# A change to a kernel

A Trainium2 kernel in raw Bass. Each change is traced through the code before it is run; then its result is given, and at the end why.

## The inputs

From the reference program:

~~~python
kernel_name = 'mk_recurrent_d2_jaxref_r8_4c1522'
~~~

The reference program's inputs, by name, type and shape:

~~~text
L0_attn_x: float32 [8, 512, 256]
L0_attn_Wq: float32 [256, 256]
L0_attn_Wk: float32 [64, 256]
L0_attn_Wv: float32 [64, 256]
L0_attn_Wo: float32 [256, 256]
L0_ffn_W1: float32 [1024, 256]
L0_ffn_W2: float32 [256, 1024]
L0_ffn_W3: float32 [1024, 256]
L1_attn_Wq: float32 [256, 256]
L1_attn_Wk: float32 [256, 256]
L1_attn_Wv: float32 [256, 256]
L1_attn_Wo: float32 [256, 256]
L1_attn_lambda_q1: float32 [8]
L1_attn_lambda_k1: float32 [8]
L1_attn_lambda_q2: float32 [8]
L1_attn_lambda_k2: float32 [8]
L1_attn_subln_weight: float32 [16]
L1_ffn_gate_w: float32 [8, 256]
L1_ffn_gate_bias: float32 [8]
L1_ffn_shared_gw: float32 [704, 256]
L1_ffn_shared_dw: float32 [256, 352]
L1_ffn_up_w: float32 [8, 352, 256]
L1_ffn_down_w: float32 [8, 256, 176]
~~~

## The kernel

This version passes the check below. Parts that the changes do not touch are left out, as marked.

~~~python
import math
from contextlib import ExitStack
import concourse.bass as bass
from concourse import mybir
F32 = mybir.dt.float32
F32R = mybir.dt.float32r
BF16 = mybir.dt.bfloat16
I32 = mybir.dt.int32
ALU = mybir.AluOpType
ACT = mybir.ActivationFunctionType
AX = mybir.AxisListType
P = 128
T = 512
NT = T // P
C = 256
KC = C // P
B = 8
G4 = 4
UNITS = (4, 8)
U0 = (0, UNITS[0])
U_ALL = sum(UNITS)
DH = (16, 8)
DV = 16
NV = (4, 16)
ROWS = (48, 32)
EXP_SCALE = (1.0 / math.sqrt(16), 1.0 / math.sqrt(8))
HT = (8, 14)
J_ALL = sum(HT)
SHARED_T = 3
NE = 8
EH = 176
EPS = 1e-5
LAMBDA_INIT = 0.8 - 0.6 * math.exp(-0.3 * 12)
BIG = 3.0e38
QK_MAX = 1.0e18
RSQRT_MAGIC = 1597463007.0
MROW = P - 1
PACKS = 11
SCORE_PACKS = [(0, g, 1) for g in range(4)] + [(1, g, 1) for g in range(4)] + [(2, 0, 2), (2, 2, 2), (3, 0, 4)]
MAX_PACKS = [(3, g, 1) for g in range(4)] + [(2, g, 1) for g in range(4)] + [(1, 0, 2), (1, 2, 2), (0, 0, 4)]
PACKS_TO = (4, 8, 10, 11)
SLOPES = [float((2.0 ** -0.5) ** (h + 1)) for h in range(16)]
TILE_IN = {0: 0, 1: 2, 2: 4, 3: 6, 4: 13}
TILE_AFTER = {0: 1, 1: 3, 2: 5, 3: 7, 4: 14, 5: 15, 6: 16, 7: 17, 8: 18, 9: 19, 10: 20, 11: 21}
FRONT_TILES = (8, 9, 10, 11, 12)
UP_SLOTS = 3
RMS_STEPS = 17
PROJ = [
    [(True, 0, 128, 0), (False, 256, 64, 0), (True, 128, 128, 8)],
    [(True, 0, 128, 0), (False, 256, 128, 0), (True, 128, 128, 16), (False, 384, 128, 16)],
]
PASSES = ((0, 0), (0, 1), (1, 0))
UP_STEPS = KC * len(PASSES)
def layer_of(u):
    return 0 if u < UNITS[0] else 1
def last_of_layer(u):
    return u in (UNITS[0] - 1, U_ALL - 1)
def layer_tile(j):
    return (0, j) if j < HT[0] else (1, j - HT[0])
def gate_segments(n):
    r, out = P * n, []
    while r < P * n + P:
        e = r // EH
        m = min(EH * (e + 1), P * n + P) - r
        out.append((e, r - P * n, m))
        r += m
    return out
def gated_layers_kernel(nc, x_in, w0_qk, w0_v, w0_o, w_up, w0_down, w1_qk, w1_v, w1_o, w1_down,
                        w1_gate, gate_bias, lambdas, subln, c_ident, c_hadamard, c_dist, c_causal, out):
    with ExitStack() as ctx:
        def sb(name, shape, dt=F32):
            return ctx.enter_context(nc.sbuf_tensor(name, shape, dt))
        def sem(name):
            s = ctx.enter_context(nc.semaphore(name))
            body_sems.append(s)
            return s
        def clear_all():
            first, last = body_sems[0].num, body_sems[-1].num
            assert last - first + 1 == len(body_sems)
            nc.sync.sem_clear(range(first, last + 1))
        body_sems = []
        dram = lambda name, shape: nc.dram_tensor(name, shape, F32, kind="Internal").ap()
# ... lines 83 to 86 left out
        wqk = [sb("wqk0", [P, 2, KC, 320], F32R), sb("wqk1", [P, 2, KC, 512], F32R)]
# ... lines 88 to 102 left out
        upring = sb("upring", [P, UP_SLOTS, 2, 2, KC, P], F32R)
# ... lines 104 to 110 left out
        xnT = [sb("xnT0", [P, 2, KC, T], F32R), sb("xnT1", [P, 2, KC, T], F32R)]
# ... lines 112 to 130 left out
        bank = [ctx.enter_context(nc.psum_tensor(f"bank{i}", [P, 512], F32)) for i in range(8)]
        MX, SC, PV, MISC, FB = bank[0:2], bank[2:4], bank[4], bank[5], bank[6:8]
# ... lines 133 to 160 left out
        with nc.Block() as block:
            @block.sync
            def _(sp):
# ... lines 164 to 183 left out
                for s in range(n_ustage):
                    sp.wait_ge(s_uout[s], 16 * len(range(s, J_ALL, n_ustage)))
            @block.gpsimd
            def _(pool):
                for dst, src in ((dist[:], c_dist), (wo[0][:], w0_o), (wo[1][:], w1_o), (wdown[1][:], w1_down)):
                    nc.gpsimd.dma_start(dst, src).then_inc(s_big, 16)
                pool.wait_ge(s_zero, 1)
                for img in (q_img[1], k_img[1]):
                    nc.gpsimd.dma_start(img[:, 24:32, :], zero_t).then_inc(s_pad, 16)
                pool.wait_ge(s_pad, 32)
                nc.gpsimd.dma_start(k_img[1][3:32:4, 31, :], ones_row[0:8, :]).then_inc(s_ones, 16)
                pool.wait_ge(s_ones, 16)
                pool.wait_ge(s_big, 64)
# ... lines 197 to 256 left out
            def _(pe):
                pe.wait_ge(s_fw, 14)
                pe.wait_ge(s_small, 96)
                for t in range(HT[0]):
                    if t >= 4:
                        pe.wait_ge(s_hade, t - 3)
                    nc.tensor.matmul(bank[t % 4][:, 0:C], hadamard, tmp8[:, t, :], start=True, stop=True).then_inc(s_had, 1)
                pe.wait_ge(s_zero, 1)
                nc.tensor.matmul(PV[:], zero_t[:, 0, 0:P], zero_t[:, 0, :], start=True, stop=True)
        with nc.Block() as block:
            @block.sync
            def _(sp):
                for s in (0, 1):
                    sp.dma_start(kring[0][MROW:MROW + 1, s, :].bitcast(F32), ones_row[0:1, :]).then_inc(s_kones, 16)
                sp.wait_ge(s_kones, 32)
# ... lines 272 to 278 left out
        s_xn, s_xnTp, s_xnhi, s_xnlo = two("xn_ready"), two("xnT_in_psum"), two("xnT_high_ready"), two("xnT_low_ready")
        s_proj, s_pc = two("projection_in_psum"), two("projection_copied")
        s_phi, s_plo = two("projection_high_ready"), two("projection_low_ready")
        s_img = [[sem(f"image_written_{l}_{i}") for i in range(len(PROJ[l]))] for l in (0, 1)]
        s_vp, s_v = two("v_in_psum"), two("v_ready")
# ... lines 284 to 309 left out
        s_t = sem("tanh_ready")
        s_gu = sem("gate_half_used")
        s_h = sem("hidden_ready")
        s_hw = sem("hidden_weighted")
# ... lines 314 to 319 left out
        s_gx = sem("gated_ready")
        s_xr = sem("x_updated")
        s_out = sem("out_written")
        def stage(i, part):
            return slots[:, 2 * i + part, :]
        def wait_images(eng, l, tiles):
            for i in range(tiles):
                eng.wait_ge(s_img[l][i], 48)
        def mx(u):
            return (0, 0) if u == 0 else (1, u - 1)
        def load_x(sp, t0):
            sp.dma_start(xin[:], x_in[t0, :].rearrange("(t p) c -> p t c", p=P)).then_inc(s_x, 16)
        def write_images(sp, l, tiles):
            for i in tiles:
                is_q, _, m, h0 = PROJ[l][i]
                d = DH[l]
                img = (q_img if is_q else k_img)[l][h0:h0 + m // d]
                sp.wait_ge(s_phi[l], i + 1)
                sp.wait_ge(s_plo[l], i + 1)
                for t, part in enumerate((0, 0, 1) if is_q else (0, 1, 0)):
                    sp.dma_start(img[:, d * t:d * t + d, :], stage(i, part)[0:m, :]).then_inc(s_img[l][i], 16)
        def ring_load(sp, u):
# ... lines 342 to 351 left out
            else:
                wait_images(sp, 1, 2 if w < 4 else 4)
                for g in range(G4):
                    sp.dma_start(qring[1][32 * g:32 * g + 32, s, g, :].bitcast(F32), q_img[1][4 * w + g]).then_inc(done, 16)
                sp.dma_start(kring[1][:, s, :].bitcast(F32),
                             k_img[1][4 * w:4 * w + 4].rearrange("g r n -> (g r) n")).then_inc(done, 16)
        def wait_ring(eng, u):
            if u == 0:
                eng.wait_ge(s_ring[0], 32)
            elif u >= 2:
                eng.wait_ge(s_ringn[u % 2], 16 * sum(2 if layer_of(i) == 0 else 5 for i in range(2 + u % 2, u + 1, 2)))
        def max_row(sp, u):
            k, n = mx(u)
            sp.wait_ge(s_mc[k], n + 1)
            sp.dma_start(qring[layer_of(u)][MROW:MROW + 1, u % 2, :, :].rearrange("a g (t n) -> a (g t) n", t=NT)
                         .bitcast(F32), mneg[:].bitcast(F32)).then_inc(s_mrow[k], 16)
        def up_load(sp, j, done=None):
            if j >= UP_SLOTS:
                sp.wait_ge(s_u, j - UP_SLOTS + 1)
            sp.dma_start(upring[:, j % UP_SLOTS].rearrange("p a h k n -> p (a h k n)").bitcast(F32), up_img[j])\
                .then_inc(done or s_up[j % UP_SLOTS], 16)
        def product(out_ap, a, b, part_a, part_b, first=0, count=KC * len(PASSES)):
            steps = [(k, pa, pb) for k in range(KC) for pa, pb in PASSES]
            for n in range(first, first + count):
                k, pa, pb = steps[n]
                last = nc.tensor.matmul(out_ap, part_a(a, pa, k), part_b(b, pb, k), start=(n == 0),
                                        stop=(n == len(steps) - 1))
            return last
        def pe_turn(pe, l, half):
            pe.wait_ge(s_xn[l], half + 1)
            if half:
                pe.wait_ge(s_xnlo[l], KC)
            for k in range(KC):
                for tt in (2 * half, 2 * half + 1):
                    last = nc.tensor.transpose(MX[k][:, tt * P:(tt + 1) * P], xn[l][:, tt, k * P:(k + 1) * P], ident[:])
            last.then_inc(s_xnTp[l], 1)
        def pe_project(pe, l, i):
            _, c0, m, _ = PROJ[l][i]
            if l == 0 and i == 2:
                pe.wait_ge(s_pc[0], 1)
            bk = [[MX[0], MX[1], MX[0]], [SC[0], SC[1], MX[0], MX[1]]][l][i]
            product(bk[0:m, :], wqk[l], xnT[l], lambda w, p, k: w[:, p, k, c0:c0 + m],
                    lambda t, p, k: t[:, p, k, :]).then_inc(s_proj[l], 1)
        def pe_v(pe, l):
            w = DV * NV[l]
            if l == 0:
                pe.wait_ge(s_pc[0], 2)
            for tt in range(NT):
                o = MX[1][:, tt * w:(tt + 1) * w] if l == 0 else (PV, MISC)[tt // 2][:, (tt % 2) * w:(tt % 2 + 1) * w]
                last = product(o, xnT[l], wv[l], lambda t, p, k: t[:, p, k, tt * P:(tt + 1) * P],
                               lambda w_, p, k: w_[:, p, k, :])
            last.then_inc(s_vp[l], 1)
        def pe_max_pack(pe, u, i):
            l, s = layer_of(u), u % 2
            k, before = mx(u)
            n = PACKS * before + i
            qt, g0, heads = MAX_PACKS[i]
            w = P * (qt + 1)
            if n >= 2:
                pe.wait_ge(s_mr[k], n - 1)
            bk = MX[n % 2]
            for g in range(g0, g0 + heads):
                nc.tensor.matmul(bk[:, (g - g0) * w:(g - g0 + 1) * w], qring[l][0:MROW, s, g, qt * P:(qt + 1) * P],
                                 kring[l][0:MROW, s, 0:w], start=True, stop=True)
            diag = bk[:, 0:heads * w].rearrange("p (g n) -> p g n", g=heads)[:, :, qt * P:w]
            nc.tensor.matmul(diag, ident_bf[:], causal_bf[:, 0:heads, :], start=False, stop=True,
                             skip_group_check=True).then_inc(s_mp[k], 1)
        def pe_max_turn(pe, u):
            k, n = mx(u)
            pe.wait_ge(s_mr[k], PACKS * (n + 1))
            nc.tensor.transpose(MISC[0:G4 * NT, 0:P], nmax[:, u % 2].rearrange("p g t -> p (g t)"), ident[:])\
                .then_inc(s_mT[k], 1)
# ... lines 424 to 437 left out
        def pe_pv(pe, u, kt):
            l = layer_of(u)
            if l == 0:
                pe.wait_ge(s_pm, 2 * (4 * u + kt + 1))
                pe.wait_ge(s_pm2, 4 * u + kt + 1)
            else:
                pe.wait_ge(s_pm, 8 * U0[1] + 4 * (u - U0[1]) + kt + 1)
            if kt == 0 and u:
                pe.wait_ge(s_ot, u)
            for g in range(G4):
                hv = u if l == 0 else 2 * (u - U0[1]) + g // 2
                last = nc.tensor.matmul(PV[32 * g:32 * g + DV + 1, kt * P:T], v[l][:, kt, hv, :],
                                        probs[:, kt % 2, g, 0:T - P * kt], start=(kt == 0),
                                        stop=(kt == NT - 1), skip_group_check=True)
            last.then_inc(s_pv, 1)
        def pe_out_turn(pe, u):
            pe.wait_ge(s_ot, u + 1)
            if not last_of_layer(u):
                pe.wait_ge(s_mc[1], u + 1)
            else:
                pe.wait_ge(s_on, u)
            for tt in range(NT):
                last = nc.tensor.transpose(MISC[:, tt * P:(tt + 1) * P], ot[:, tt * P:(tt + 1) * P], ident[:])
            last.then_inc(s_oTp, 1)
        def pe_up(pe, j, half, first=0, count=UP_STEPS):
            l, _ = layer_tile(j)
            if first == 0:
                if j:
                    pe.wait_ge((s_gu, s_h)[half], j)
                if j == HT[0]:
                    pe.wait_ge(s_fo, half + 1)
                if half == 0 and j >= UP_SLOTS:
                    pe.wait_ge(s_up[j % UP_SLOTS], 16 * (j // UP_SLOTS))
            last = product(FB[half][:], upring, xnT[l], lambda w, p, k: w[:, j % UP_SLOTS, p, half, k, :],
                           lambda t, p, k: t[:, p, k, :], first, count)
            if first + count == UP_STEPS:
                last.then_inc((s_g, s_u)[half], 1)
        def pe_up_between(pe, j, i):
            for n in range(2 * UP_STEPS * i // PACKS, 2 * UP_STEPS * (i + 1) // PACKS):
                pe_up(pe, j, n // UP_STEPS, n % UP_STEPS, 1)
        def pe_down(pe, l, tt, part=None):
            js = range(HT[l]) if part is None else part
            if tt == 0:
                pe.wait_ge(s_h, (HT[0], J_ALL)[l])
                if l == 1:
                    pe.wait_ge(s_hw, HT[1] - SHARED_T)
            for j in js:
                last = nc.tensor.matmul(FB[tt // 2][:, (tt % 2) * C:(tt % 2 + 1) * C], hbuf[:, j, tt * P:(tt + 1) * P],
                                        wdown[l][:, j, :], start=(j == 0), stop=(j == HT[l] - 1))
            if tt % 2 and js[-1] == HT[l] - 1:
                last.then_inc(s_dn, 1)
        def pe_o_turn(pe, l):
            pe.wait_ge(s_on, (UNITS[0], U_ALL)[l])
            if l == 1:
                pe.wait_ge(s_rm, RMS_STEPS)
            for k in range(KC):
                for tt in range(NT):
                    last = nc.tensor.transpose((PV, MISC)[k][:, tt * P:(tt + 1) * P], o_sb[l][:, tt, k * P:(k + 1) * P],
                                               ident[:])
                last.then_inc(s_oTt, 1)
        def pe_attention_out(pe, l, half):
            pe.wait_ge(s_oTs, 2 * (l + 1))
            for tt in (2 * half, 2 * half + 1):
                for k in range(KC):
                    last = nc.tensor.matmul(SC[half][:, (tt % 2) * C:(tt % 2 + 1) * C], oT[:, k, tt * P:(tt + 1) * P],
                                            wo[l][:, k, :], start=(k == 0), stop=(k == KC - 1))
            last.then_inc(s_so, 1)
        def act_turn(act, l, half):
            for k in range(KC):
                act.wait_ge(s_xnTp[l], half + 1)
                nc.scalar.copy(xnT[l][:, 0, k, half * 256:half * 256 + 256],
                               MX[k][:, half * 256:half * 256 + 256]).then_inc(s_xnhi[l], 1)
        def act_project(act, l, i):
            m = PROJ[l][i][2]
            act.wait_ge(s_pc[l], i + 1)
            nc.scalar.copy(stage(i, 0)[0:m, :].bitcast(F32R), stage(i, 1)[0:m, :]).then_inc(s_phi[l], 1)
        def act_v(act, l):
            act.wait_ge(s_vp[l], 1)
            if l == 0:
                last = nc.scalar.copy(v[0][:, :, :, 0:DV], MX[1][:, 0:256].rearrange("p (t h d) -> p t h d", t=NT, h=4))
            else:
                for i in range(2):
                    last = nc.scalar.copy(v[1][:, 2 * i:2 * i + 2, :, 0:DV],
                                          (PV, MISC)[i][:].rearrange("p (t h d) -> p t h d", t=2, h=16))
            last.then_inc(s_v[l], 1)
        def act_strips(act, u):
            for g in range(G4):
                last = nc.scalar.activation(estrip[:, g, :], dist[:], ACT.Exp, scale=-SLOPES[4 * u + g])
                if u:
                    last.then_inc(s_es, 1)
        def act_max_copy(act, u):
            k, n = mx(u)
            act.wait_ge(s_mT[k], n + 1)
            if n:
                act.wait_ge(s_mrow[1], 16 * n)
            nc.scalar.copy(mneg[:], MISC[0:G4 * NT, 0:P]).then_inc(s_mc[k], 1)
        def act_exps(act, u, i):
            n = PACKS * u + i
            kt, g0, heads = SCORE_PACKS[i]
            w = T - P * kt
            act.wait_ge(s_sc, n + 1)
            if 4 * u + kt >= 2:
                act.wait_ge(s_pv, 4 * u + kt - 1)
            if u == U0[1] and i == 0:
                wait_images(act, 1, 4)
            nc.scalar.activation(probs[:, kt % 2, g0:g0 + heads, 0:w],
                                 SC[n % 2][:, 0:heads * w].rearrange("p (g n) -> p g n", g=heads),
                                 ACT.Exp, scale=EXP_SCALE[layer_of(u)]).then_inc(s_exp, 1)
        def act_tanh(act, j):
            act.wait_ge(s_g, j + 1)
            if j:
                act.wait_ge(s_gu, j)
            if j == HT[0]:
                act.wait_ge(s_fo, 2)
            nc.scalar.activation(tb[:], FB[0][:], ACT.Tanh, scale=0.5).then_inc(s_t, 1)
        def act_tanh_down(act, l, half):
            act.wait_ge(s_dn, 2 * l + half + 1)
            act.wait_ge(s_gu, (HT[0], J_ALL)[l])
            if half:
                act.wait_ge(s_fo, 2 * l + half)
            nc.scalar.activation(tb[:], FB[half][:], ACT.Tanh, scale=0.5).then_inc(s_t, 1)
        def act_pv_copy(act, u):
            act.wait_ge(s_pv, 4 * (u + 1))
            if u:
                act.wait_ge(s_oTp, u)
            nc.scalar.copy(ot[:], PV[:]).then_inc(s_ot, 1)
        def act_o_turn(act, l):
            for k in range(KC):
                act.wait_ge(s_oTt, 2 * l + k + 1)
                nc.scalar.copy(oT[:, k, :], (PV, MISC)[k][:]).then_inc(s_oTs, 1)
        def dve_norm(dve, l, half):
            src = (xin, x)[l]
            for tt in (2 * half, 2 * half + 1):
                nc.vector.bn_stats(stats[:, tt, :], src[:, tt, :]).then_inc(s_stat[l], 1)
            dve.wait_ge(s_stat[l], 2 * half + 2)
            for tt in (2 * half, 2 * half + 1):
                nc.vector.bn_aggr(mv[:, tt, :], stats[:, tt, :]).then_inc(s_aggr[l], 1)
            dve.wait_ge(s_rstd[l], half + 1)
            for tt in (2 * half, 2 * half + 1):
                last = nc.vector.tensor_scalar(xn[l][:, tt, :], src[:, tt, :], mv[:, tt, 0:1], rstd[:, tt:tt + 1],
                                               ALU.subtract, ALU.mult)
            last.then_inc(s_xn[l], 1)
        def pool_norm(pool, l, half):
            tts = slice(2 * half, 2 * half + 2)
            pool.wait_ge(s_aggr[l], 2 * half + 2)
            nc.gpsimd.tensor_scalar(rstd[:, tts], mv[:, tts, 1], EPS, None, ALU.add).then_inc(s_veps[l], 1)
            pool.wait_ge(s_veps[l], half + 1)
            nc.gpsimd.tensor_tensor(rstd[:, tts], rstd[:, tts], minus_half[:, 0:2], ALU.pow).then_inc(s_rstd[l], 1)
        def dve_turn(dve, l, half):
            for k in range(KC):
                dve.wait_ge(s_xnhi[l], 2 * half + k + 1)
                cols = slice(half * 256, half * 256 + 256)
                nc.vector.tensor_tensor(xnT[l][:, 1, k, cols], MX[k][:, cols], xnT[l][:, 0, k, cols].bitcast(F32),
                                        ALU.subtract).then_inc(s_xnlo[l], 1)
        def dve_project(dve, l, i):
            m = PROJ[l][i][2]
            bk = [[MX[0], MX[1], MX[0]], [SC[0], SC[1], MX[0], MX[1]]][l][i]
            dve.wait_ge(s_proj[l], i + 1)
            if l == 1:
                nc.vector.tensor_scalar(stage(i, 1)[0:m, :], bk[0:m, :], QK_MAX, -QK_MAX, ALU.min,
                                        ALU.max).then_inc(s_pc[1], 1)
            else:
                nc.vector.tensor_copy(stage(i, 1)[0:m, :], bk[0:m, :]).then_inc(s_pc[0], 1)
        def pool_project(pool, l, i):
            m = PROJ[l][i][2]
            pool.wait_ge(s_phi[l], i + 1)
            nc.gpsimd.tensor_tensor(stage(i, 1)[0:m, :].bitcast(F32R), stage(i, 1)[0:m, :], stage(i, 0)[0:m, :],
                                    ALU.subtract).then_inc(s_plo[l], 1)
        def dve_maxima(dve, u, i):
            qt, g0, heads = MAX_PACKS[i]
            w = P * (qt + 1)
            k, before = mx(u)
            n = PACKS * before + i
            dve.wait_ge(s_mp[k], n + 1)
            if i == 0 and before >= 2:
                dve.wait_ge(s_mT[1], before - 1)
            nc.vector.tensor_reduce(nmax[:, u % 2, g0:g0 + heads, qt],
                                    MX[n % 2][:, 0:heads * w].rearrange("p (g n) -> p g n", g=heads),
                                    AX.X, ALU.max, negate=True).then_inc(s_mr[k], 1)
        def dve_distances(dve, u, kt, g):
            w = T - P * kt
            dve.wait_ge(s_exp, PACKS * u + PACKS_TO[kt])
            if u:
                dve.wait_ge(s_es, u)
            pr = probs[:, kt % 2, g, 0:w]
            nc.vector.scalar_tensor_tensor(pr, pr, BIG, estrip[:, g, 0:w], ALU.min, ALU.mult).then_inc(s_pm, 1)
        def pool_distances(pool, u, kt):
            w = T - P * kt
            pool.wait_ge(s_exp, PACKS * u + PACKS_TO[kt])
            if u:
                pool.wait_ge(s_es, u)
            pr = probs[:, kt % 2, 2:4, :]
            nc.gpsimd.affine_select(pr[:, :, 0:P], pr[:, :, 0:P], [[0, 2], [1, P]], ALU.is_ge, 0.0, base=0,
                                    channel_multiplier=-1).then_inc(s_pc2, 1)
            pool.wait_ge(s_pc2, 4 * u + kt + 1)
            nc.gpsimd.tensor_tensor(pr[:, :, 0:w], pr[:, :, 0:w], estrip[:, 2:4, 0:w], ALU.mult).then_inc(s_pm2, 1)
        def dve_gate_half(dve, j):
            dve.wait_ge(s_t, j + 1 + (2 if j >= HT[0] else 0))
            nc.vector.scalar_tensor_tensor(hbuf[:, layer_tile(j)[1], :], tb[:], 1.0, FB[0][:], ALU.add,
                                           ALU.mult).then_inc(s_gu, 1)
        def dve_linear_half(dve, j):
            dve.wait_ge(s_u, j + 1)
            dve.wait_ge(s_gu, j + 1)
            h = hbuf[:, layer_tile(j)[1], :]
            nc.vector.scalar_tensor_tensor(h, h, 0.5, FB[1][:], ALU.mult, ALU.mult).then_inc(s_h, 1)
        def dve_down_half(dve, l, half):
            dve.wait_ge(s_t, (HT[0], J_ALL + 2)[l] + half + 1)
            nc.vector.scalar_tensor_tensor(fo[:, 2 * half:2 * half + 2, :].rearrange("p t c -> p (t c)"), tb[:], 1.0,
                                           FB[half][:], ALU.add, ALU.mult).then_inc(s_fo, 1)
        def dve_normalise(dve, u):
            l = layer_of(u)
            dve.wait_ge(s_oTp, u + 1)
            m = MISC[:].rearrange("p (a c) -> p a c", c=32)
            if u:
                dve.wait_ge(s_on, u)
            nc.vector.reciprocal(rden[:], m[:, :, DV]).then_inc(s_rd, 1)
            dve.wait_ge(s_rd, u + 1)
            if l == 0:
                o = o_sb[0][:, :, 64 * u:64 * u + 64].rearrange("p t (g d) -> p t g d", g=G4)
            else:
                w = u - U0[1]
                o = on[:, :, 4 * w:4 * w + 4, :]
            nc.vector.tensor_tensor(
                o, MISC[:].rearrange("p (t g c) -> p t g c", t=NT, g=G4)[:, :, :, 0:DV],
                rden[:].rearrange("p (t g) -> p t g", t=NT).unsqueeze(3).to_broadcast([P, NT, G4, DV]),
                ALU.mult).then_inc(s_on, 1)
# ... lines 664 to 687 left out
        def dve_rms(dve):
# ... lines 689 to 693 left out
            def step(instruction):
                nonlocal n
                n += 1
                instruction.then_inc(s_rm, 1)
                dve.wait_ge(s_rm, n)
            dve.wait_ge(s_on, U_ALL)
            step(nc.vector.scalar_tensor_tensor(o3, pair[:, :, 1, :], lam[:, 5:6], pair[:, :, 0, :], ALU.mult, ALU.add))
            dve.wait_ge(s_xnTp[0], 2)
# ... lines 702 to 713 left out
        def dve_update_x(dve, l, half):
            dve.wait_ge(s_so, 2 * l + half + 1)
            dve.wait_ge(s_fo, 2 * l + half + 1)
            tts = slice(2 * half, 2 * half + 2)
            f = fo[:, tts, :].rearrange("p t c -> p (t c)")
            nc.vector.scalar_tensor_tensor(f, SC[half][:], 0.5, f, ALU.mult, ALU.mult).then_inc(s_gx, 1)
            dve.wait_ge(s_gx, 2 * l + half + 1)
            nc.vector.tensor_tensor(x[:, tts, :], (xin, x)[l][:, tts, :], fo[:, tts, :], ALU.add).then_inc(s_xr, 1)
            dve.wait_ge(s_xr, 2 * l + half + 1)
        with nc.Block() as block:
            @block.sync
            def _(sp):
                load_x(sp, slice(0, T))
                for j in range(UP_SLOTS):
                    up_load(sp, j, s_uppre)
                write_images(sp, 0, range(3))
                ring_load(sp, 0)
                ring_load(sp, 1)
                max_row(sp, 0)
                wait_images(sp, 0, 3)
                sp.wait_ge(s_ring[1], 32)
                sp.wait_ge(s_uppre, 16 * UP_SLOTS)
                sp.wait_ge(s_mrow[0], 16)
            @block.tensor
            def _(pe):
                for half in (0, 1):
                    pe_turn(pe, 0, half)
                pe.wait_ge(s_xnlo[0], 2 * KC)
                for i in range(3):
                    pe_project(pe, 0, i)
                pe_v(pe, 0)
                wait_ring(pe, 0)
                pe.wait_ge(s_v[0], 1)
                for i in range(PACKS):
                    pe_max_pack(pe, 0, i)
                pe_max_turn(pe, 0)
            @block.scalar
            def _(act):
                for half in (0, 1):
                    act_turn(act, 0, half)
                for i in range(3):
                    act_project(act, 0, i)
                act_v(act, 0)
                act_strips(act, 0)
                act_max_copy(act, 0)
            @block.vector
            def _(dve):
                dve.wait_ge(s_x, 16)
                for half in (0, 1):
                    dve_norm(dve, 0, half)
                for half in (0, 1):
                    dve_turn(dve, 0, half)
                for i in range(3):
                    dve_project(dve, 0, i)
                for i in range(PACKS):
                    dve_maxima(dve, 0, i)
            @block.gpsimd
            def _(pool):
                for half in (0, 1):
                    pool_norm(pool, 0, half)
                for i in range(3):
                    pool_project(pool, 0, i)
# ... lines 776 to 778 left out
        with nc.Fori(0, B) as b:
            with nc.Block() as block:
                @block.sync
                def _(sp):
                    def rest_of_unit(u):
                        for j in (TILE_IN.get(u), TILE_AFTER.get(u)):
                            if j is not None and UP_SLOTS <= j + 2 < J_ALL:
                                up_load(sp, j + 2)
                        if not last_of_layer(u) and not last_of_layer(u + 1):
                            sp.wait_ge(s_sc, PACKS * (u + 1))
                            ring_load(sp, u + 2)
                        if not last_of_layer(u):
                            max_row(sp, u + 1)
# ... lines 792 to 803 left out
                    for u in range(UNITS[0], U_ALL):
                        rest_of_unit(u)
                    sp.wait_ge(s_u, J_ALL)
                    for j in range(UP_SLOTS):
                        sp.dma_start(upring[:, j].rearrange("p a h k n -> p (a h k n)").bitcast(F32), up_img[j])\
# ... lines 809 to 819 left out
                    sp.wait_ge(s_ring[1], 32)
                    sp.wait_ge(s_uppre, 16 * UP_SLOTS)
                    sp.wait_ge(s_mrow[0], 16)
                    sp.wait_ge(s_out, 32)
                @block.tensor
                def _(pe):
                    def unit(u):
                        more = not last_of_layer(u)
                        if more:
                            wait_ring(pe, u + 1)
                        for i in range(PACKS):
                            pe_score_pack(pe, u, i)
                            if more:
                                pe_max_pack(pe, u + 1, i)
                            if u in TILE_IN:
                                pe_up_between(pe, TILE_IN[u], i)
                            if i == 2 and u not in U0:
                                pe_out_turn(pe, u - 1)
                            if i == (7, 5)[layer_of(u)]:
                                pe_pv(pe, u, 0)
                            if u == U_ALL - 1 and i in (3, 7):
                                pe_turn(pe, 0, (3, 7).index(i))
                        pe_pv(pe, u, 1)
                        if more:
                            if u:
                                pe.wait_ge(s_on, u)
                            pe_max_turn(pe, u + 1)
                        pe_up(pe, TILE_AFTER[u], 0)
                        pe_pv(pe, u, 2)
                        pe_up(pe, TILE_AFTER[u], 1)
                        pe_pv(pe, u, 3)
                        if u == UNITS[0] - 1:
                            pe_out_turn(pe, u)
                    for u in range(UNITS[0]):
                        unit(u)
                    pe_down(pe, 0, 0)
                    pe_down(pe, 0, 1)
                    pe_o_turn(pe, 0)
                    pe_attention_out(pe, 0, 0)
                    pe_down(pe, 0, 2)
                    pe_down(pe, 0, 3)
                    pe_turn(pe, 1, 0)
                    pe_attention_out(pe, 0, 1)
                    pe_turn(pe, 1, 1)
                    pe.wait_ge(s_xnlo[1], 2 * KC)
                    pe_project(pe, 1, 0)
                    pe_project(pe, 1, 1)
                    pe_v(pe, 1)
                    pe_project(pe, 1, 2)
                    pe_project(pe, 1, 3)
                    pe.wait_ge(s_v[1], 1)
                    for tt in range(NT):
                        last = product(MISC[:, tt * NE:(tt + 1) * NE], xnT[1], wgate,
                                       lambda t, p, k: t[:, p, k, tt * P:(tt + 1) * P], lambda w, p, k: w[:, p, k, :])
                    last.then_inc(s_rp, 1)
                    for j in FRONT_TILES[:2]:
                        pe_up(pe, j, 0)
                        pe_up(pe, j, 1)
                    pe.wait_ge(s_rtk, 9)
                    for tt in range(NT):
                        last = nc.tensor.transpose(MISC[0:NE, tt * P:(tt + 1) * P], rt[:, 4, tt, :], ident[:])
                    last.then_inc(s_rT, 1)
                    pe.wait_ge(s_pc[1], 4)
                    wait_ring(pe, UNITS[0])
                    for i in range(PACKS):
                        pe_max_pack(pe, UNITS[0], i)
                        if i in (2, 4):
                            pe_up(pe, FRONT_TILES[2], (2, 4).index(i))
                        if i in (6, 8):
                            pe_up(pe, FRONT_TILES[3], (6, 8).index(i))
                    pe.wait_ge(s_rTc, 1)
                    pe_max_turn(pe, UNITS[0])
                    pe_up(pe, FRONT_TILES[4], 0)
                    pe_up(pe, FRONT_TILES[4], 1)
                    for u in range(UNITS[0], U_ALL):
                        unit(u)
                    pe.wait_ge(s_xnlo[0], 2 * KC)
                    for i in range(3):
                        pe_project(pe, 0, i)
                    pe_v(pe, 0)
                    pe_out_turn(pe, U_ALL - 1)
                    pe_down(pe, 1, 0)
                    pe_down(pe, 1, 1)
                    wait_ring(pe, 0)
                    pe.wait_ge(s_v[0], 1)
# ... lines 905 to 920 left out
                def _(act):
                    def unit(u):
                        for i in range(PACKS):
                            act_exps(act, u, i)
                            if i == 1 and u not in U0:
                                act_pv_copy(act, u - 1)
                            if i == 6 and u in TILE_IN:
                                act_tanh(act, TILE_IN[u])
                            if u == U_ALL - 1 and i in (5, 9):
                                act_turn(act, 0, (5, 9).index(i))
                        if not last_of_layer(u):
                            act_max_copy(act, u + 1)
                        act_tanh(act, TILE_AFTER[u])
                        if u < UNITS[0] - 1:
                            act.wait_ge(s_pm, 8 * u + 8)
                            act.wait_ge(s_pm2, 4 * u + 4)
                            act_strips(act, u + 1)
                        if last_of_layer(u):
                            act_pv_copy(act, u)
                    for u in range(UNITS[0]):
                        unit(u)
                    act_tanh_down(act, 0, 0)
                    act_o_turn(act, 0)
                    act_tanh_down(act, 0, 1)
                    act_turn(act, 1, 0)
                    act_turn(act, 1, 1)
                    act_project(act, 1, 0)
                    act_project(act, 1, 1)
                    act_v(act, 1)
                    act_project(act, 1, 2)
                    act_project(act, 1, 3)
                    act.wait_ge(s_rp, 1)
                    nc.scalar.activation(rt[:, 0].rearrange("p t e -> p (t e)"), MISC[:, 0:NT * NE], ACT.Tanh,
                                         scale=0.5).then_inc(s_rsg, 1)
                    for j in FRONT_TILES[:2]:
                        act_tanh(act, j)
                    act.wait_ge(s_rT, 1)
# ... lines 958 to 971 left out
                    act_tanh_down(act, 1, 1)
                    act.wait_ge(s_mrow[1], 16 * (U_ALL - 1))
                    act_max_copy(act, 0)
                @block.vector
                def _(dve):
                    def unit(u):
                        more = not last_of_layer(u)
                        for i in range(PACKS):
                            if more:
                                dve_maxima(dve, u + 1, i)
                            if layer_of(u) == 0 and i in (4, 5, 8, 9):
                                dve_distances(dve, u, (4, 8).index(i // 4 * 4), i % 2)
                            if i == 0 and u not in U0:
                                dve_linear_half(dve, TILE_AFTER[u - 1])
                            if i == 4 and u not in U0:
                                dve_normalise(dve, u - 1)
                            if u in TILE_IN and i == 7:
                                dve_gate_half(dve, TILE_IN[u])
                        if u in TILE_IN:
                            dve_linear_half(dve, TILE_IN[u])
                        if layer_of(u) == 0:
                            for kt in (2, 3):
                                for g in (0, 1):
                                    dve_distances(dve, u, kt, g)
                        dve_gate_half(dve, TILE_AFTER[u])
                        if last_of_layer(u):
                            dve_linear_half(dve, TILE_AFTER[u])
                            if u < U_ALL - 1:
                                dve_normalise(dve, u)
                    for u in range(UNITS[0]):
                        unit(u)
                    dve_down_half(dve, 0, 0)
                    dve_update_x(dve, 0, 0)
                    dve_norm(dve, 1, 0)
                    dve_down_half(dve, 0, 1)
                    dve_turn(dve, 1, 0)
                    dve_update_x(dve, 0, 1)
                    dve_norm(dve, 1, 1)
                    dve_turn(dve, 1, 1)
                    for i in range(4):
                        dve_project(dve, 1, i)
                    dve_gate_half(dve, FRONT_TILES[0])
                    dve_linear_half(dve, FRONT_TILES[0])
                    dve_router(dve)
                    dve_gate_half(dve, FRONT_TILES[1])
                    dve_linear_half(dve, FRONT_TILES[1])
                    for i in range(PACKS):
                        dve_maxima(dve, UNITS[0], i)
# ... lines 1020 to 1023 left out
                        if i == 8:
                            dve_gate_half(dve, FRONT_TILES[3])
                    dve_linear_half(dve, FRONT_TILES[3])
                    dve_gate_half(dve, FRONT_TILES[4])
                    dve_linear_half(dve, FRONT_TILES[4])
                    for u in range(UNITS[0], U_ALL - 1):
                        unit(u)
                    dve_linear_half(dve, TILE_AFTER[U_ALL - 2])
                    dve.wait_ge(s_x, 16)
                    for half in (0, 1):
                        dve_norm(dve, 0, half)
                    dve_normalise(dve, U_ALL - 2)
                    for half in (0, 1):
                        dve_turn(dve, 0, half)
                    dve_gate_half(dve, TILE_AFTER[U_ALL - 1])
                    dve_linear_half(dve, TILE_AFTER[U_ALL - 1])
                    for i in range(3):
                        dve_project(dve, 0, i)
                    dve_normalise(dve, U_ALL - 1)
                    dve_rms(dve)
                    dve_down_half(dve, 1, 0)
                    dve.wait_ge(s_mT[1], U_ALL - 2)
                    for i in range(PACKS):
                        dve_maxima(dve, 0, i)
# ... lines 1048 to 1052 left out
                def weigh(pool, j):
                    n = j - HT[0] - SHARED_T
                    if n < 0:
                        return
                    pool.wait_ge(s_h, j + 1)
                    pool.wait_ge(s_gr[n % 2], 16 * sum(len(gate_segments(m)) for m in range(n % 2, n + 1, 2)))
                    h = hbuf[:, j - HT[0], :]
                    nc.gpsimd.tensor_tensor(h, h, gring[:, n % 2, :], ALU.mult).then_inc(s_hw, 1)
                def gate_load(pool, j):
                    n = j - HT[0] - SHARED_T
                    if n < 0 or j >= J_ALL:
                        return
                    if n >= 2:
                        pool.wait_ge(s_hw, n - 1)
                    for e, r, m in gate_segments(n):
                        nc.gpsimd.dma_start(gring[r:r + m, n % 2, :],
                                            gate_img[e].partition_broadcast(m)).then_inc(s_gr[n % 2], 16)
                @block.gpsimd
                def _(pool):
# ... lines 1072 to 1080 left out
                    pool.wait_ge(s_rimg, 16)
                    first = HT[0] + SHARED_T
                    gate_load(pool, first)
                    gate_load(pool, first + 1)
                    for j in FRONT_TILES:
                        if j >= first:
                            weigh(pool, j)
                            gate_load(pool, j + 2)
                    for u in range(UNITS[0], U_ALL):
                        if u == U_ALL - 1:
                            for half in (0, 1):
                                pool_norm(pool, 0, half)
                        for kt in range(NT):
                            pool.wait_ge(s_exp, PACKS * u + PACKS_TO[kt])
                            pr = probs[:, kt % 2, :, 0:P]
                            nc.gpsimd.affine_select(pr, pr, [[0, G4], [1, P]], ALU.is_ge, 0.0, base=0,
                                                    channel_multiplier=-1).then_inc(s_pm, 1)
                            if kt == 0 and u - 1 in TILE_AFTER and u > UNITS[0]:
                                weigh(pool, TILE_AFTER[u - 1])
                                gate_load(pool, TILE_AFTER[u - 1] + 2)
                        if u in TILE_IN:
                            weigh(pool, TILE_IN[u])
                            gate_load(pool, TILE_IN[u] + 2)
                    weigh(pool, TILE_AFTER[U_ALL - 1])
                    for i in range(3):
                        pool_project(pool, 0, i)
# ... lines 1107 to 1110 left out
def kernel(**inputs):
# ... lines 1112 to 1115 left out
    def chunks(w):
        return np.ascontiguousarray(w.T.reshape(KC, P, -1).transpose(1, 0, 2))
    def up_tiles(gate, lin):
        both = np.stack([gate, lin]).reshape(2, -1, P, KC, P)
        return both.transpose(1, 4, 0, 3, 2).reshape(-1, P, 2 * KC * P)
    def down_tiles(w):
        return np.ascontiguousarray(w.T.reshape(-1, P, C).transpose(1, 0, 2))
# ... lines 1123 to 1156 left out
    args = [nc.dram_tensor("in_" + n, v.shape, mybir.dt.from_np(v.dtype), kind="ExternalInput").ap()
            for n, v in arrays.items()]
    out = nc.dram_tensor("out", (B * T, C), F32, kind="ExternalOutput").ap()
# ... lines 1160 to 1163 left out
~~~

## The check

Each version is built for the chip and then run in the instruction-level simulator with its race detector on. The run must end, and the outputs must be finite and agree with the reference within bounds. A version can fail by a data race, a semaphore race, a deadlock, NaN or inf, wrong values, a read of memory that it has not written, or a refusal by the build. The simulator fills memory that was never written with NaN and refuses most reads of bytes that still belong to an earlier tile.

## Change 1, to the kernel above

~~~diff
--- before.py
+++ after.py
@@ -40,8 +40,8 @@
 MAX_PACKS = [(3, g, 1) for g in range(4)] + [(2, g, 1) for g in range(4)] + [(1, 0, 2), (1, 2, 2), (0, 0, 4)]
 PACKS_TO = (4, 8, 10, 11)
 SLOPES = [float((2.0 ** -0.5) ** (h + 1)) for h in range(16)]
-TILE_IN = {0: 0, 1: 2, 2: 4, 3: 6, 4: 13}
-TILE_AFTER = {0: 1, 1: 3, 2: 5, 3: 7, 4: 14, 5: 15, 6: 16, 7: 17, 8: 18, 9: 19, 10: 20, 11: 21}
+TILE_IN = {0: 0, 1: 2, 2: 4, 3: 6, 11: 20}
+TILE_AFTER = {0: 1, 1: 3, 2: 5, 3: 7, 4: 13, 5: 14, 6: 15, 7: 16, 8: 17, 9: 18, 10: 19, 11: 21}
 FRONT_TILES = (8, 9, 10, 11, 12)
 UP_SLOTS = 3
 RMS_STEPS = 17
@@ -385,22 +385,28 @@
                 for tt in (2 * half, 2 * half + 1):
                     last = nc.tensor.transpose(MX[k][:, tt * P:(tt + 1) * P], xn[l][:, tt, k * P:(k + 1) * P], ident[:])
             last.then_inc(s_xnTp[l], 1)
-        def pe_project(pe, l, i):
+        def token_half(half):
+            return slice(0, T) if half is None else slice(half * T // 2, (half + 1) * T // 2)
+        def pe_project(pe, l, i, half=None):
             _, c0, m, _ = PROJ[l][i]
+            cols = token_half(half)
             if l == 0 and i == 2:
                 pe.wait_ge(s_pc[0], 1)
             bk = [[MX[0], MX[1], MX[0]], [SC[0], SC[1], MX[0], MX[1]]][l][i]
-            product(bk[0:m, :], wqk[l], xnT[l], lambda w, p, k: w[:, p, k, c0:c0 + m],
-                    lambda t, p, k: t[:, p, k, :]).then_inc(s_proj[l], 1)
-        def pe_v(pe, l):
+            last = product(bk[0:m, cols], wqk[l], xnT[l], lambda w, p, k: w[:, p, k, c0:c0 + m],
+                           lambda t, p, k: t[:, p, k, cols])
+            if half != 0:
+                last.then_inc(s_proj[l], 1)
+        def pe_v(pe, l, tts=range(NT)):
             w = DV * NV[l]
             if l == 0:
                 pe.wait_ge(s_pc[0], 2)
-            for tt in range(NT):
+            for tt in tts:
                 o = MX[1][:, tt * w:(tt + 1) * w] if l == 0 else (PV, MISC)[tt // 2][:, (tt % 2) * w:(tt % 2 + 1) * w]
                 last = product(o, xnT[l], wv[l], lambda t, p, k: t[:, p, k, tt * P:(tt + 1) * P],
                                lambda w_, p, k: w_[:, p, k, :])
-            last.then_inc(s_vp[l], 1)
+            if tt == NT - 1:
+                last.then_inc(s_vp[l], 1)
         def pe_max_pack(pe, u, i):
             l, s = layer_of(u), u % 2
             k, before = mx(u)
@@ -459,29 +465,34 @@
             for tt in range(NT):
                 last = nc.tensor.transpose(MISC[:, tt * P:(tt + 1) * P], ot[:, tt * P:(tt + 1) * P], ident[:])
             last.then_inc(s_oTp, 1)
-        def pe_up(pe, j, half, first=0, count=UP_STEPS):
+        def pe_up(pe, j, half, first=0, count=UP_STEPS, tokens=None):
             l, _ = layer_tile(j)
-            if first == 0:
+            cols = token_half(tokens)
+            if first == 0 and tokens != 1:
                 if j:
                     pe.wait_ge((s_gu, s_h)[half], j)
                 if j == HT[0]:
                     pe.wait_ge(s_fo, half + 1)
                 if half == 0 and j >= UP_SLOTS:
                     pe.wait_ge(s_up[j % UP_SLOTS], 16 * (j // UP_SLOTS))
-            last = product(FB[half][:], upring, xnT[l], lambda w, p, k: w[:, j % UP_SLOTS, p, half, k, :],
-                           lambda t, p, k: t[:, p, k, :], first, count)
-            if first + count == UP_STEPS:
+            last = product(FB[half][:, cols], upring, xnT[l], lambda w, p, k: w[:, j % UP_SLOTS, p, half, k, :],
+                           lambda t, p, k: t[:, p, k, cols], first, count)
+            if first + count == UP_STEPS and tokens != 0:
                 last.then_inc((s_g, s_u)[half], 1)
         def pe_up_between(pe, j, i):
             for n in range(2 * UP_STEPS * i // PACKS, 2 * UP_STEPS * (i + 1) // PACKS):
                 pe_up(pe, j, n // UP_STEPS, n % UP_STEPS, 1)
         def pe_down(pe, l, tt, part=None):
             js = range(HT[l]) if part is None else part
-            if tt == 0:
-                pe.wait_ge(s_h, (HT[0], J_ALL)[l])
-                if l == 1:
-                    pe.wait_ge(s_hw, HT[1] - SHARED_T)
             for j in js:
+                if tt == 0 and j == 0:
+                    pe.wait_ge(s_h, (HT[0], J_ALL)[l] - 1)
+                    if l == 1:
+                        pe.wait_ge(s_hw, HT[1] - SHARED_T - 1)
+                if tt == 0 and j == HT[l] - 1:
+                    pe.wait_ge(s_h, (HT[0], J_ALL)[l])
+                    if l == 1:
+                        pe.wait_ge(s_hw, HT[1] - SHARED_T)
                 last = nc.tensor.matmul(FB[tt // 2][:, (tt % 2) * C:(tt % 2 + 1) * C], hbuf[:, j, tt * P:(tt + 1) * P],
                                         wdown[l][:, j, :], start=(j == 0), stop=(j == HT[l] - 1))
             if tt % 2 and js[-1] == HT[l] - 1:
@@ -848,33 +859,44 @@
                         pe_pv(pe, u, 2)
                         pe_up(pe, TILE_AFTER[u], 1)
                         pe_pv(pe, u, 3)
-                        if u == UNITS[0] - 1:
-                            pe_out_turn(pe, u)
                     for u in range(UNITS[0]):
                         unit(u)
+                    some, rest = range(HT[0] // 2), range(HT[0] // 2, HT[0])
                     pe_down(pe, 0, 0)
+                    pe_out_turn(pe, UNITS[0] - 1)
                     pe_down(pe, 0, 1)
                     pe_o_turn(pe, 0)
+                    pe_down(pe, 0, 2, some)
                     pe_attention_out(pe, 0, 0)
-                    pe_down(pe, 0, 2)
-                    pe_down(pe, 0, 3)
+                    pe_down(pe, 0, 2, rest)
+                    pe_attention_out(pe, 0, 1)
+                    pe_down(pe, 0, 3, some)
                     pe_turn(pe, 1, 0)
-                    pe_attention_out(pe, 0, 1)
+                    pe_down(pe, 0, 3, rest)
+                    pe.wait_ge(s_xnlo[1], KC)
+                    pe_v(pe, 1, (0, 1))
+                    pe.wait_ge(s_gx, 1)
+                    pe_project(pe, 1, 0, 0)
+                    pe.wait_ge(s_gx, 2)
+                    pe_project(pe, 1, 1, 0)
                     pe_turn(pe, 1, 1)
+                    pe_up(pe, FRONT_TILES[0], 0, tokens=0)
+                    pe_up(pe, FRONT_TILES[0], 1, tokens=0)
                     pe.wait_ge(s_xnlo[1], 2 * KC)
-                    pe_project(pe, 1, 0)
-                    pe_project(pe, 1, 1)
-                    pe_v(pe, 1)
+                    pe_project(pe, 1, 0, 1)
+                    pe_project(pe, 1, 1, 1)
+                    pe_v(pe, 1, (2, 3))
                     pe_project(pe, 1, 2)
                     pe_project(pe, 1, 3)
+                    pe_up(pe, FRONT_TILES[0], 0, tokens=1)
+                    pe_up(pe, FRONT_TILES[0], 1, tokens=1)
                     pe.wait_ge(s_v[1], 1)
                     for tt in range(NT):
                         last = product(MISC[:, tt * NE:(tt + 1) * NE], xnT[1], wgate,
                                        lambda t, p, k: t[:, p, k, tt * P:(tt + 1) * P], lambda w, p, k: w[:, p, k, :])
                     last.then_inc(s_rp, 1)
-                    for j in FRONT_TILES[:2]:
-                        pe_up(pe, j, 0)
-                        pe_up(pe, j, 1)
+                    pe_up(pe, FRONT_TILES[1], 0)
+                    pe_up(pe, FRONT_TILES[1], 1)
                     pe.wait_ge(s_rtk, 9)
                     for tt in range(NT):
                         last = nc.tensor.transpose(MISC[0:NE, tt * P:(tt + 1) * P], rt[:, 4, tt, :], ident[:])
@@ -887,9 +909,10 @@
                             pe_up(pe, FRONT_TILES[2], (2, 4).index(i))
                         if i in (6, 8):
                             pe_up(pe, FRONT_TILES[3], (6, 8).index(i))
+                    pe_up(pe, FRONT_TILES[4], 0, 0, 4)
                     pe.wait_ge(s_rTc, 1)
                     pe_max_turn(pe, UNITS[0])
-                    pe_up(pe, FRONT_TILES[4], 0)
+                    pe_up(pe, FRONT_TILES[4], 0, 4, UP_STEPS - 4)
                     pe_up(pe, FRONT_TILES[4], 1)
                     for u in range(UNITS[0], U_ALL):
                         unit(u)
@@ -941,8 +964,8 @@
                         unit(u)
                     act_tanh_down(act, 0, 0)
                     act_o_turn(act, 0)
+                    act_turn(act, 1, 0)
                     act_tanh_down(act, 0, 1)
-                    act_turn(act, 1, 0)
                     act_turn(act, 1, 1)
                     act_project(act, 1, 0)
                     act_project(act, 1, 1)
@@ -1003,8 +1026,8 @@
                     dve_down_half(dve, 0, 0)
                     dve_update_x(dve, 0, 0)
                     dve_norm(dve, 1, 0)
+                    dve_turn(dve, 1, 0)
                     dve_down_half(dve, 0, 1)
-                    dve_turn(dve, 1, 0)
                     dve_update_x(dve, 0, 1)
                     dve_norm(dve, 1, 1)
                     dve_turn(dve, 1, 1)
@@ -1033,8 +1056,10 @@
                     for half in (0, 1):
                         dve_norm(dve, 0, half)
                     dve_normalise(dve, U_ALL - 2)
-                    for half in (0, 1):
-                        dve_turn(dve, 0, half)
+                    dve_turn(dve, 0, 0)
+                    dve_gate_half(dve, TILE_IN[U_ALL - 1])
+                    dve_turn(dve, 0, 1)
+                    dve_linear_half(dve, TILE_IN[U_ALL - 1])
                     dve_gate_half(dve, TILE_AFTER[U_ALL - 1])
                     dve_linear_half(dve, TILE_AFTER[U_ALL - 1])
                     for i in range(3):
@@ -1087,10 +1112,9 @@
                             weigh(pool, j)
                             gate_load(pool, j + 2)
                     for u in range(UNITS[0], U_ALL):
-                        if u == U_ALL - 1:
-                            for half in (0, 1):
-                                pool_norm(pool, 0, half)
                         for kt in range(NT):
+                            if u == U_ALL - 1 and kt < 2:
+                                pool_norm(pool, 0, kt)
                             pool.wait_ge(s_exp, PACKS * u + PACKS_TO[kt])
                             pr = probs[:, kt % 2, :, 0:P]
                             nc.gpsimd.affine_select(pr, pr, [[0, G4], [1, P]], ALU.is_ge, 0.0, base=0,
~~~

### Trace

1. Hunks in order.
 - Tables: TILE_IN[4]=13 becomes TILE_IN[11]=20; TILE_AFTER[4..10] becomes 13..19 and [11] stays 21.
 - token_half, pe_project half, pe_v tts: column halves of SC[0], SC[1]; s_proj and s_vp rise on the last part only.
 - pe_up tokens: halves of FB[0], FB[1]; waits on the first part, s_g/s_u on the last. pe_down: the s_h and s_hw waits move into the j loop and are one lower at j=0.
 - PE body: pe_out_turn(3) moves after pe_down(0,0); pe_down(0,2) and pe_down(0,3) are split; half products of layer 1 start early, with new waits on s_gx and s_xnlo[1].
 - Front tile 12: its first four steps precede pe_max_turn.
 - ACT and DVE: the layer 1 half 0 turn precedes the second down tanh / down half. DVE end: turn(0,0), gate 20, turn(0,1), linear 20. Pool: pool_norm(0,kt) sits inside the kt loop of u=11.

2. Tables. All of 0..21 must occur once: 0..7 in units 0 to 3, 8..12 in front, 13..19 after units 4 to 10, 20 in and 21 after unit 11. Ring loads: u=4 loads 15 (13+2), u=10 loads 21, and at u=11 both 22 and 23 fail `j + 2 < J_ALL`. Before, u=4 also loaded 15 first, so the same tiles are expected from the front lines (partly left out). Consumption stays in rising j, which the s_gu and s_h counts need.

3. Half products. Does a second `start=True` in the same bank lose the first half? pe_project(1,0,0) completes all six steps into SC[0] columns 0:256 before pe_project(1,0,1) starts 256:512. The Trainium skill's PSUM page says that the first matmul clears bits over the bank, not data; the first group adds nothing afterwards, so its values stand. The same holds for FB[0] with tokens 0 then 1, and for PV with tts 0, 1. In pe_down(0,2) `some` is j 0..3 and `rest` is 4..7; pe_down(0,3,some) opens FB[1] only after tt=2 has ended. attention_out and pe_turn write SC and MX between the parts, other banks.

4. Buffers of the early products. pe_v(1,(0,1)) writes PV, which act_o_turn copied; pe_attention_out waited `s_oTs` 2, so both copies are done. SC[0] was read by dve_update_x(0,0), and `pe.wait_ge(s_gx, 1)` covers it; SC[1] is covered by s_gx 2. xnT half 0 needs s_xnlo[1] >= 2, which is waited, and the high part precedes each low one. pe_up(8,0) waits s_gu 8 and s_fo 1; pe_up(8,1) waits s_h 8 and s_fo 2, after both down halves. No access there is loose.

5. Can the new order around layer 1 deadlock? DVE: update_x(0,0), norm(1,0), turn(1,0), down_half(0,1). turn needs act_turn(1,0), which needs pe_turn(1,0), which needs s_xn[1] 1 from norm. PE has by then issued attention_out(0,0) and down(0,2) with no unmet wait. Then pe_down(0,3,rest) gives s_dn 2, ACT's tanh_down half 1 follows, and s_t 10 lets down_half(0,1) run. PE waits s_gx 2, which update_x(0,1) gives before PE needs pe_turn(1,1). The chain moves.

6. Moved pe_out_turn(3). It waits s_ot 4 and s_on 3; pe_down(0,0) before it waits s_h 8 at j=7, from dve_linear_half(7), which precedes dve_normalise(3) on DVE. No cycle. pe_o_turn still waits s_on 4.

7. Unit 11. ACT at i=5 turns half 0, at i=6 tanh(20), at i=9 turns half 1; DVE follows with turn(0,0), gate 20, turn(0,1), linear 20. PE's pe_turn(0,1) at i=7 waits s_xnlo[0] 2, from turn(0,0). pe_up(20,1) starts at i=6 and waits s_h 20, from linear 19 before dve_norm. Pool: norm(0,0), then s_exp for packs 0..3, then weigh(19) needing s_h 20, then norm(0,1). Score pack 3 is issued before pe_turn at i=3, so exp 4 does not depend on norm half 1. At the end weigh(20), then weigh(21), in order. No cycle is seen in the printed lines.

8. Now pe_down(0,0), the lowered wait. At j=0 the code waits `pe.wait_ge(s_h, (HT[0], J_ALL)[l] - 1)`, that is s_h >= 7, then writes `FB[tt // 2][:, ...]` = FB[0] columns 0:256. s_h 7 means dve_linear_half(6). Who still reads FB[0] for tile 7? act_tanh(7) reads FB[0][:] and dve_gate_half(7) reads FB[0][:] before raising s_gu to 8. Old wait s_h >= 8 implied both, as dve_linear_half(7) waits s_gu 8.

9. Is that order still supplied by another wait? PE at the end of unit(3): pe_up(7,0) waits s_gu 7 and raises s_g to 8; pe_pv(3,2); pe_up(7,1) waits s_h 7; pe_pv(3,3) waits s_pm 2*(12+3+1)=32 and s_pm2 16. Then pe_down(0,0). On DVE unit(3) runs linear_half(6), the four distances of kt 2 and 3, then `dve_gate_half(dve, TILE_AFTER[u])` with 7. So nothing orders the PE write to FB[0] with ACT's tanh(7) or DVE's gate(7).

10. Timing on that edge. After distance 32 DVE goes straight to gate 7 over 512 columns of FB[0], if tanh is done; PE on the same semaphore issues four 128-column matmuls of pv(3,3), then the first pe_down matmul into FB[0]. Pool's multiply, if later, would delay PE, and that is chance. Same bank, all 128 partitions: a PE write against a VectorE read, the collision that the PSUM page describes. Besides, gate 7 could multiply down products in place of gate values.

11. Layer 1's pe_down(1,0): s_h >= 21 at j=0 with FB[0] last read by gate 21. PE has run pe_project(0,2) waiting s_pc[0] 1, from dve_project after dve_linear_half(21) on DVE. DVE raises s_pc[0] behind that, and linear 21 itself waited on s_gu 22, so the reads are done. hbuf j=12 (tile 20) is covered by s_h 21, and s_hw 10 covers tiles up to 20. Only layer 0 is exposed.

12. Front tile 12: pe_up(12,0,0,4) waits s_gu 12 and s_up; the remainder has first=4, so no repeat wait, and the accumulation stays in FB[0] while MISC is written. It closes.

13. Weighing: deadlock, semaphore counts and operands close in the printed lines. The fault is pe_down(0,0)'s first matmul into FB[0] after s_h 7, unordered with act_tanh(7) and dve_gate_half(7). It lies on every batch pass, the first included, and is met before any output compares. The forecast is a data race on the PSUM bank FB[0].

Verdict before the run: it fails with a data race (chance of passing: 5 in 100).

### Result

The version failed with a data race.

~~~text
PsumBankConflict: PSUM bank conflict (core 0): PE WRITE(bank6) and the earlier Activation READ(bank6) both use PSUM bank 6, partitions 0-31, and nothing orders them: the earlier instruction is Activation instruction #119 and engine PE is only synchronized with Activation instructions through #118.
Prior Instruction I-2913 : ACT Activation wait:S[gate_half_used]>=7 out=[dt.float32@tb_set:[[512, 128], [1, 512]]] in=[dt.float32@bank6_set:[[512, 128], [1, 512]], 0, 0.5, 0] func=ActivationFunctionType.Tanh  update:S[tanh_ready]++1
Current Instruction I-1391 :  PE Matmult wait:S[hidden_ready]>=7 out=[dt.float32@bank6_set:[[512, 128], [1, 256]]] in=[dt.float32@wdown0_set:[[2048, 128], [1, 256]], dt.float32@hbuf_set:[[7168, 128], [1, 128]]] start_tensor_calc=True stop_tensor_calc=False tile_size=(128, 128) tile_position=(0, 0) 
~~~

## Trying a fix

Steps 8 and 9 found it: I-1391 is pe_down(0,0) after hidden_ready 7; I-2913 is act_tanh(7) reading bank6, FB[0]. The first matmul must also wait for s_gu 8, which covers the tanh and gate reads while keeping the early start before linear half 7.

~~~diff
--- before.py
+++ after.py
@@ -487,4 +487,5 @@
             for j in js:
                 if tt == 0 and j == 0:
+                    pe.wait_ge(s_gu, (HT[0], J_ALL)[l])
                     pe.wait_ge(s_h, (HT[0], J_ALL)[l] - 1)
                     if l == 1:
~~~

dve_gate_half(7) waits s_t 8 and raises s_gu to 8 when its own read of FB[0] ends, so both reads precede the write. Gate 8 comes only after later PE work. In layer 1, s_gu 22 comes from gate 21 without needing pe_down. The main risk is a second fault hidden in the reordered layer 1 start, or an order in left-out ACT lines around tile 12; the printed waits close. Chance of passing: 87 in 100.

The patched version passed the check.

The pass confirms that ordering `pe_down`'s first matmul after gate 7 cures the race and that the reordered layer 1 start and tile 12 build and run in the simulator; the patched version was not run on a chip. The wait on `s_gu` gives up only an overlap that was never safe: linear half 7 may still run beside the first down products. In layer 1 the wait for 22 repeats an order that step 11 found already supplied.

## Why change 1 failed

The deciding rule is bank ownership: a TensorE write and another engine's read of one PSUM bank and 32-partition quadrant must be ordered, and here the write has to follow the reads for tile 7. It comes from the message and the Trainium skill's PSUM page, which has TensorE writes colliding with ScalarE or VectorE reads of one bank and quadrant on silicon, with wrong data, so a chip whose accesses overlap would be harmed (not run).

Before the change, the wait for `s_h` 8 followed gate 7 through `dve.wait_ge(s_gu, j + 1)`.

The trace in hindsight. The forecast was right, and steps 8 and 9 decided it. The message shows the tanh pair; the VectorE read of gate 7 was likewise unordered but is not named in it.

Step 2 leaned partly on left-out lines, and steps 7 and 13 vouch for the printed lines only; the patched version's pass settles the doubt over those left out in the simulator only.

To carry over. When a wait before a PSUM write is lowered, or moved past another wait, list every engine that still reads that bank for the last tile, and check that the remaining waits follow each of those reads.
